# A change to a kernel

A Trainium2 kernel in raw Bass. Each change is traced through the code before it is run; then its result is given, and at the end why.

## The inputs

From the reference program:

~~~python
kernel_name = 'mk_gnn_resnorm_d2_gnn_r32_08b7fe'
_drawn_inputs = setup_inputs
def setup_inputs(seed: int=0):
    np.random.seed(seed)
    _w = jnp.asarray
    def _rec_inputs():
        import jax
        import jax.numpy as jnp
        _gk = jax.random.key(seed)
        x = -0.0002117 + 1 * jax.random.normal(jax.random.fold_in(_gk, 1), (3125, 256), jnp.float32)
        src = jax.random.randint(jax.random.fold_in(_gk, 2), (50000,), 0, 3125, jnp.int32)
        dst = jnp.minimum((3125 * jax.random.uniform(jax.random.fold_in(_gk, 3), (50000,)) ** 2.0).astype(jnp.int32), 99999)
        _o = jnp.argsort(dst, stable=True)
        src = src[_o]
        dst = dst[_o]
        edge_weight = jax.random.uniform(jax.random.fold_in(_gk, 12), (50000,), jnp.float32, 0.0, 1)
        return (x, src, dst, edge_weight)
    x, src, dst, edge_weight = _rec_inputs()
    def _L0_gnn_setup():
        import jax, jax.numpy as jnp
        import numpy as np
        N_NODES = 3125
        N_EDGES = 50000
        IN_FEATS = 256
        OUT_FEATS = 256
        key = jax.random.key(seed)
        k_h, k_norm, k_w, k_b, k_src, k_dst = jax.random.split(key, 6)
        stdv = 1.0 / np.sqrt(OUT_FEATS)
        return {'h': jax.random.normal(k_h, (N_NODES, IN_FEATS), dtype=jnp.float32), 'sym_norm': jax.random.uniform(k_norm, (N_EDGES,), dtype=jnp.float32), 'W': jax.random.uniform(k_w, (IN_FEATS, OUT_FEATS), dtype=jnp.float32, minval=-stdv, maxval=stdv), 'b': jax.random.uniform(k_b, (OUT_FEATS,), dtype=jnp.float32, minval=-stdv, maxval=stdv), 'src': jax.random.randint(k_src, (N_EDGES,), 0, N_NODES, dtype=jnp.int32), 'dst': jax.random.randint(k_dst, (N_EDGES,), 0, N_NODES, dtype=jnp.int32)}
    _L0_gnn_all = _L0_gnn_setup()
    _L0_gnn_in = {k: v for k, v in _L0_gnn_all.items() if k in ('W', 'b')}
    del _L0_gnn_all
    def _L1_gnn_setup():
        import jax, jax.numpy as jnp
        import numpy as np
        N_NODES = 50000
        N_EDGES = 25000
        HIDDEN = 256
        K_HOP = 3
        key = jax.random.key(seed)
        k1, k2, k3, k4 = jax.random.split(key, 4)
        x = jax.random.normal(k1, (N_NODES, HIDDEN), dtype=jnp.float32)
        W = jax.random.normal(k2, (K_HOP, HIDDEN, HIDDEN), dtype=jnp.float32) / jnp.sqrt(HIDDEN).astype(jnp.float32)
        b = jnp.zeros((K_HOP, HIDDEN), dtype=jnp.float32)
        src = jax.random.randint(k3, (N_EDGES,), 0, N_NODES, dtype=jnp.int32)
        dst = jax.random.randint(k4, (N_EDGES,), 0, N_NODES, dtype=jnp.int32)
        return {'x': x, 'W': W, 'b': b, 'src': src, 'dst': dst}
    _L1_gnn_all = _L1_gnn_setup()
    _L1_gnn_in = {k: v for k, v in _L1_gnn_all.items() if k in ('W', 'b')}
    del _L1_gnn_all
    return {'x': x, 'src': src, 'dst': dst, 'edge_weight': edge_weight, 'L0_gnn_W': _L0_gnn_in['W'], 'L0_gnn_b': _L0_gnn_in['b'], 'L1_gnn_W': _L1_gnn_in['W'], 'L1_gnn_b': _L1_gnn_in['b']}
def setup_inputs(seed=0):
    import zlib
    import numpy as np
    out = dict(_drawn_inputs(seed))
    spreads = {'L1_gnn_b': (0.0, 0.1)}
    factors = {'L0_gnn_b': 2.893}
    for name, (base, spread) in spreads.items():
        noise = np.random.default_rng([zlib.crc32(name.encode()), seed]).standard_normal(out[name].shape)
        drawn = base * np.exp(spread * noise) if base else spread * noise
        out[name] = jnp.asarray(drawn.astype(out[name].dtype))
    for name, factor in factors.items():
        out[name] = (out[name] * factor).astype(out[name].dtype)
    return out
~~~

## The kernel

This version passes the check below. Parts that the changes do not touch are left out, as marked.

~~~python
import concourse.bass as bass
from concourse import mybir
from contextlib import ExitStack
F32 = mybir.dt.float32
F16 = mybir.dt.float16
BF16 = mybir.dt.bfloat16
I32 = mybir.dt.int32
ALU = mybir.AluOpType
ACT = mybir.ActivationFunctionType
AX = mybir.AxisListType
P = 128
N, D, E = 3125, 256, 50000
HOPS = 3
NT = -(-N // P)
NLAST = N - (NT - 1) * P
NPAD = NT * P
HALVES = D // P
PARTS = 3
BC = 2
UB = 4
UC = UB * BC
NU = -(-E // (P * UC))
CH = NU * UC
SETS = 2
NPAIRS = NU // 2
assert NU == 2 * NPAIRS + 1
NB = NU * UB
W = 64
WB = 32
WA = 16
ND = 1536
GC = 512
GD = ND // GC
AW = ND + WA
ACCW = NPAD + W
MN = NT * WA
LEAD = 9
DENSE_UNITS = 11
HOP_UNITS = 15
ROW_BLOCKS = 6
FIRST = NU - HOP_UNITS
EVACS = (4, 8, DENSE_UNITS)
CHOOSE = 3
REST = 24
TAILS = {8: (0, 2), 9: (2, 5), 10: (5, 8), 11: (8, 12), 12: (12, 17), 13: (17, 21), 14: (21, REST)}
EARLY_TILES = 8
LATE_UNITS = 12
LOOP_UNITS = NU - LATE_UNITS
LOOP_PAIRS = LOOP_UNITS // 2
assert LOOP_UNITS == 2 * LOOP_PAIRS + 1
LATE_TAILS = {1: (0, 2), 2: (2, 4), 3: (4, 6), 4: (6, 8), 5: (8, 10), 6: (10, 12), 7: (12, 15), 8: (15, 18),
              9: (18, 20), 10: (20, 21), 11: (21, 22)}
LATE_REST = 24
LAG = 3
CHUNKS = -(-E // P)
assert CHUNKS > CH - BC
COUNTED = 3
REST_1 = 22
DEGREES = {6: (0, 8), 10: (8, 16), 11: (16, 19), 12: (19, 21), 13: (21, 22)}
SCALED = [*DEGREES.values(), (REST_1, NT)]
PADU = 2
HEAD = 21
PAD_DST = 8000
EXACT = 256.0
BEHIND = 1
HALF = UB // 2
LINE = 32
def settled(i, b):
    tiles = max([hi for u, (lo, hi) in [*TAILS.items(), *DEGREES.items()] if u <= i], default=0)
    return tiles - 1 if i == HOP_UNITS - 1 and b < HALF else tiles
def needed(u, b):
    late = [hi for i, (lo, hi) in LATE_TAILS.items() if LOOP_UNITS + i <= u + 1]
    return max([settled(u - FIRST, b), *late, (LATE_REST if b >= HALF else LATE_REST - 1) if u == NU - 1 else 0])
def late_tails(i, b):
    lo, hi = LATE_TAILS.get(i, (0, 0))
    return [lo + k for k in range(hi - lo) if k * (2 if hi - lo == 2 else 1) == b]
def tails_in(f, i):
    lo, hi = TAILS.get(i, (0, 0))
    return lo, min(hi, REST_1) if f == 1 else hi
def tails_at(f, i, blocks):
    lo, hi = tails_in(f, i)
    return [lo + k for k in range(hi - lo) if min(k + int(i == DENSE_UNITS), UB - 1) in blocks]
def slots_of(b, u=0):
    return [k for k in range(b * BC, (b + 1) * BC) if u * UC + k < CHUNKS]
NEED_STEPS = [n for n in range(NB) if n == 0 or needed(*divmod(n, UB)) > needed(*divmod(n - 1, UB))]
SPREAD = 16
EPS = 1e-5
def gnn_program(nc, x, src_c, dst_c, wt_c, dst_r, w0, b0, w1, b1, out):
    ctx = ExitStack()
    with ctx:
        def sb(name, shape, dt):
            return ctx.enter_context(nc.sbuf_tensor(name, shape, dt))
        def ps(name, shape):
            return ctx.enter_context(nc.psum_tensor(name, shape, F32))
        def sem(name):
            return ctx.enter_context(nc.semaphore(name))
        cmin_d = nc.dram_tensor("cmin_d", (1, CH), F32).ap()
        stat_d = nc.dram_tensor("stat_d", (3, NB), F32).ap()
        x1_d = nc.dram_tensor("x1_d", (NPAD, D), F32).ap()
        hp_d = [nc.dram_tensor(f"hp_d{i}", (NPAD, PARTS * D), BF16).ap() for i in range(2)]
# ... lines 101 to 109 left out
        KEY, SRCR, LOC, WT, SRCT = range(5)
        srow = sb("srow", [NB // BC, 2 * BC * BC + 3 * BC], F32)
        stat = sb("stat", [P, 3, NB], F32)
        LEAST, BUILT, RANGE = range(3)
# ... lines 114 to 134 left out
        A = sb("A", [P, NT, AW], BF16)
        hp = sb("hp", [P, NT, PARTS, D], BF16)
# ... lines 137 to 142 left out
        IN_ROWS = ROW_BLOCKS * BC * PARTS * D // 2 // D
# ... lines 144 to 148 left out
        def in_hp(shape, dt):
            at[0] = -(-at[0] // LINE) * LINE
            size = 1
            for n in shape[1:]:
                size *= n
            size *= 2 if dt in (F32, I32) else 1
            view = hp_flat[0:shape[0], at[0]:at[0] + size]
            at[0] += size
            return view if dt is BF16 else view.bitcast(dt)
        RD = BC * BC * P
# ... lines 159 to 183 left out
        def row_slot(p, k):
            n = p * UC + k
            return rows_f[:, n * D:n * D + D]
        def row_of(n, k):
            return n % ROW_BLOCKS * BC + k % BC
        norm = sb("norm", [P, 2, NT], F32)
        ring = sb("ring", [P, ACCW], F32)
        indeg = ring[0:1, :]
        viol = sb("viol", [P, 1], F32)
        xp = ring[:, 0:4 * D].rearrange("p (k d) -> p k d", k=4)
        vv = ring[:, 4 * D:8 * D].rearrange("p (k d) -> p k d", k=4)
        xin = ring[:, 8 * D:12 * D].rearrange("p (k d) -> p k d", k=4)
        res = ring[:, 4 * D:12 * D].rearrange("p (k d) -> p k d", k=8)
        xp_mid = edge_mem[:, 0:4 * D].rearrange("p (k d) -> p k d", k=4)
        vv_mid = edge_mem[:, 4 * D:8 * D].rearrange("p (k d) -> p k d", k=4)
        def xp_of(f):
            return xp_mid if 0 < f < HOPS else xp
        def vv_of(f):
            return vv_mid if 0 < f < HOPS else vv
        bst = sb("bst", [P, 4, 6], F32)
        mv = sb("mv", [P, 4, 2], F32)
# ... lines 205 to 211 left out
        def share_bank(f, i):
            return psG if i == 0 else psH
        def share(f, b):
            at = (b % 2) * HALVES * W
            bank = share_bank(f, b // 2) if f or b < 2 else psW[b - 2]
            return bank[:, at:at + HALVES * W].rearrange("p (h d) -> p h d", h=HALVES)
        def share_deg(f, b):
            at = 2 * HALVES * W + (b % 2) * W
            return share_bank(f, b // 2)[0:1, at:at + W]
        s_in = sem("s_in")
        s_inr = sem("s_inr")
        s_src = sem("s_src")
        s_wts = sem("s_wts")
        s_need = sem("s_need")
        s_iota = sem("s_iota")
        s_const = sem("s_const")
        s_hist = sem("s_hist")
        s_srow = sem("s_srow")
        s_sd = sem("s_sd")
        s_cmin = sem("s_cmin")
        s_cbase = sem("s_cbase")
        s_st = sem("s_st")
        s_scal = sem("s_scal")
        s_dve = sem("s_dve")
        s_tick = sem("s_tick")
        s_viol = sem("s_viol")
        s_vsum = sem("s_vsum")
        s_deg = sem("s_deg")
        s_norm = sem("s_norm")
        s_bld = sem("s_bld")
        s_clear = sem("s_clear")
        s_eq = sem("s_eq")
        s_unit = sem("s_unit")
        s_evac = sem("s_evac")
        s_adda = sem("s_adda")
        s_csum = sem("s_csum")
        s_ind = sem("s_ind")
        s_bias = sem("s_bias")
        s_late = sem("s_late")
        s_path = sem("s_path")
        s_turn = sem("s_turn")
        HOP_LANDED = [sem(f"hop_landed{g}") for g in range(ROW_BLOCKS)]
        def landed_by(f, n):
            own = [16 * len(slots_of(m % UB, FIRST + m // UB)) for m in range(n % ROW_BLOCKS, HOP_UNITS * UB, ROW_BLOCKS)]
            return (f - 1) * sum(own) + sum(own[:n // ROW_BLOCKS + 1])
        def phase_sems(f):
            first, last, name = f == 0, f == HOPS, f"f{f}"
            def only(use, what):
                return sem(f"{name}_{what}") if use else None
            return {
                "landed": [[sem(f"{name}_landed{p}_{b}") for b in range(UB)] for p in range(SETS)] if first
                else HOP_LANDED,
                "staged": sem(f"{name}_staged"),
                "hot": sem(f"{name}_hot"),
                "done": sem(f"{name}_done"),
                "added": sem(f"{name}_added"),
                "round": sem(f"{name}_round"),
                "lin": sem(f"{name}_lin"),
                "nrm": sem(f"{name}_nrm"),
                "clear": only(not first, "clear"),
                "degs": only(f == 1, "degs"),
                "dense": only(not first, "dense"),
                "aggr": only(not first, "aggr"),
                "xin": [sem(f"{name}_xin{k}") for k in range(8 if last else 4)] if first or last else None,
                "out": [sem(f"{name}_out{k}") for k in range(4)] if first or last else None,
                "free": only(first or last, "free"),
                "var": only(first or last, "var"),
                "std": only(first or last, "std"),
                "vhi": only(not last, "vhi"),
                "rem": only(not last, "rem"),
                "mid": only(not last, "mid"),
                "low": only(not last, "low"),
                "hpd": only(not last, "hpd"),
            }
        S = [phase_sems(f) for f in range(HOPS + 1)]
        EARLY = {
# ... lines 288 to 294 left out
        LATE = {
# ... lines 296 to 300 left out
        def tile_rows(t):
            return NLAST if t == NT - 1 else P
        def even_parts(t):
            even = tile_rows(t) // SPREAD * SPREAD
            return [r for r in ((0, even), (even, tile_rows(t))) if r[0] < r[1]]
        def rounds_of(eng):
            return eng.value_load(scal[0:1, 0:1], min_val=1, max_val=NPAD // WA + 1)
        def build_pairs_of(eng):
            return eng.value_load(scal[0:1, 1:2], min_val=1, max_val=NPAIRS)
        def loop_pairs_of(eng):
            return eng.value_load(scal[0:1, 2:3], min_val=LOOP_PAIRS, max_val=NPAIRS)
        def loop_units_of(eng):
            return eng.value_load(scal[0:1, 3:4], min_val=LOOP_UNITS - 1, max_val=NU * (NPAD // WA + 1))
        def extra_rounds_of(eng):
            return eng.value_load(scal[0:1, 4:5], min_val=0, max_val=NPAD // WA + 1)
# ... lines 316 to 320 left out
            def pair(m, j, build):
                for p in (1, 0):
                    u = 2 * m + 2 - p
                    use = j * NPAIRS + m if p else j * (NPAIRS + 1) + m + 1
                    unit(u, p, use, j * NU + u, j * nbu + u if build else None, j * (2 * NPAIRS) + u)
# ... lines 326 to 342 left out
        def loop_end(eng):
            return eng.snap(loop_units_of(eng) * UB)
        def free_at(first, q, b):
            return q * UB + UB + b + 1 if first else q * UB + b + 1
        def build_banks(b):
            return [psA[b % 2][:, c * GC:c * GC + MN] for c in range(BC)]
        def col_sum(g):
            return (psA[1][0:1, 0:GC], psA[1][0:1, GC:2 * GC], psH[0:1, 0:GC])[g]
        def lin_bank(f, t):
            if f == 0 and t >= LATE_REST:
                return psW[t % 2][:, 0:D]
            return psA[int(f > 0 and t >= EARLY_TILES)][:, (t % 2) * GC:(t % 2) * GC + D]
        def turned(lo, hi):
            return psA[0][:, GC + lo:GC + hi]
        def psD(g, h):
            return psA[g][:, h * GC:(h + 1) * GC] if g < 2 else psW[h][:, :]
        OPEN0, REST0, CLOSE0 = 7, 8, 6
        PER0 = OPEN0 + REST0 + CLOSE0
        CLEARS = 3
        ADDA = 1 + (UB - 1) * BC
        block = ctx.enter_context(nc.Block())
        @block.sync
        def _(sp):
# ... lines 366 to 381 left out
            for f in range(HOPS + 1):
# ... lines 383 to 387 left out
                def load(t):
                    k, n = t % depth, P if last else tile_rows(t)
                    if t >= depth:
                        sp.wait_ge(s["free"], t - depth + 1)
                    if t == NT - 1 and f == 0:
                        sp.wait_ge(s_const, 2)
                    sp.dma_start(slots[0:n, k, :], source[t * P:t * P + n, :]).then_inc(s["xin"][k], 16)
# ... lines 395 to 397 left out
                for step in range(NT + 3):
                    t = step
                    if (f == 0 or last) and t < NT:
                        if t + depth - 1 < NT:
                            load(t + depth - 1)
                        if f == 0:
                            sp.wait_ge(s["nrm"], t + 1)
                            sp.dma_start(x1_d[t * P:(t + 1) * P, :], xp[:, t % 4, :]).then_inc(s["out"][t % 4], 16)
                        else:
                            sp.wait_ge(s["nrm"], t + 1)
                            for lo, hi in even_parts(t):
                                sp.dma_start(out[t * P + lo:t * P + hi, :],
                                             xp[lo:hi, t % 4, :]).then_inc(s["out"][t % 4], 16)
                    t = step - 3
                    if not last and t >= 0:
                        sp.wait_ge(s["low"], t + 1)
                        sp.dma_start(hp_d[f % 2][t * P:(t + 1) * P, :],
                                     hp[:, t, :, :].rearrange("p k d -> p (k d)")).then_inc(s["hpd"], 16)
                if f == 0 or last:
                    for k in range(4):
# ... lines 418 to 438 left out
            def gather_unit(p, q, j):
                for b in range(UB):
                    pool.wait_ge(S[0]["staged"], (q + SETS * j) * UB + b + 1)
                    pool.sem_inc(s_tick, 1)
                    for c in range(BC):
                        k = b * BC + c
                        at = p * UC + k
                        pool.indirect_dma_start(row_slot(p, k), None, x,
                                                bass.IndirectOffsetOnAxis(ap=stage[:, at:at + 1], axis=0)
                                                ).then_inc(S[0]["landed"][p][b], 16)
# ... lines 449 to 483 left out
                def hop_gather(r, n, k, column):
                    pool.indirect_dma_start(rows[:, row_of(n, k), :], None, hp_d[(f - 1) % 2],
                                            bass.IndirectOffsetOnAxis(ap=column, axis=0)
                                            ).then_inc(r["landed"][n % ROW_BLOCKS], 16)
# ... lines 488 to 509 left out
        def _(act):
            act.wait_ge(s_src, 16)
            nc.scalar.copy(stage[:, :], src[:, 0:SETS * UC]).then_inc(S[0]["staged"], SETS * UB)
            act.wait_ge(s_const, 1)
            nc.scalar.copy(acc[:, :, :].rearrange("p h n -> p (h n)"),
                           zcol[:, 0:1].to_broadcast([P, HALVES * ACCW])).then_inc(S[0]["added"], 1)
            def evacuate(b, n):
                act.wait_ge(s_adda, n * BC + 1)
                for c, bank in enumerate(build_banks(b)):
                    act.wait_ge(s_bld, n * BC + c + 1 + UC)
                    nc.scalar.copy(share_a[:, b * BC + c, :], bank).then_inc(s_evac, 1)
            def stage_block(u, p, b):
                at = p * UC + b * BC
                nc.scalar.copy(stage[:, at:at + BC],
                               src[:, bass.ds(u * UC + b * BC, BC)]).then_inc(S[0]["staged"], 1)
            def first_unit(u, p, use, q, qb, late):
                first = isinstance(u, int)
                for b in range(UB):
                    if b >= BEHIND:
                        stage_next(u, p, q, b - BEHIND)
                    elif not first:
                        stage_next(u - 1, (p - 1) % SETS, q - 1, b + UB - BEHIND)
                    if qb is not None:
                        evacuate(b, qb * UB + b)
                    if b == 0 and not first:
                        columns_of_next(u, p, q)
            def columns_of_next(u, p, q):
                if not isinstance(u, int):
                    act.wait_ge(S[0]["hot"], q * UB)
                nc.scalar.copy(unit_tabs[(p + 1) % SETS][:, :, :].rearrange("p i c -> p (i c)"),
                               edge_mem[:, bass.ds(u * 5 * UC + 5 * UC, 5 * UC)]).then_inc(s_unit, 1)
            def stage_next(u, p, q, b):
                act.wait_ge(S[0]["done"], q * UB + (SETS * UB + b + 1))
                stage_block(u + SETS, p, b)
            def stage_rest(j, loop_groups):
                last = loop_groups * SETS
                for b in range(UB - BEHIND, UB):
                    stage_next(last, 0, j * NU + last, b)
            def clear():
                for bank in (psG, *psW):
                    nc.scalar.copy(bank[:, :], zcol[:, 0:1].to_broadcast([P, GC])).then_inc(s_clear, 1)
            def open_round(j):
                with act.If(j > 0):
                    act.wait_ge(S[0]["round"], j * PER0 + CLOSE0 + 1)
                    act.sem_inc(s_tick, 1)
                    clear()
                    act.wait_ge(S[0]["done"], (j * NU + SETS) * UB)
                    act.wait_ge(S[0]["staged"], j * ((NU + SETS) * UB))
                    act.sem_inc(s_tick, 1)
                    for p in range(SETS):
                        for b in range(UB):
                            stage_block(p, p, b)
                act.wait_ge(s_clear, j * CLEARS + CLEARS)
            def columns_of_first(j):
                act.wait_ge(S[0]["round"], j * PER0 + PER0)
                columns_of_next(0, 0, j * NU)
            clear()
            nc.scalar.copy(A[:, :, :].rearrange("p q d -> p (q d)").bitcast(F32),
                           zcol[:, 0:1].to_broadcast([P, NT * AW // 2])).then_inc(s_adda, 1)
            act.sem_inc(s_adda, ADDA - 1)
            act.sem_inc(s_evac, 2 * BC)
            first_block_loops(act, first_unit, ahead=open_round, after_first=columns_of_first, after_loops=stage_rest)
            act.wait_ge(s_deg, 1)
            nc.scalar.activation(norm[:, 0, :], norm[:, 0, :], ACT.Sqrt).then_inc(s_norm, 1)
            act.wait_ge(s_norm, 1)
            def tail(f, steps):
                s = S[f]
                last = f == HOPS
                xp, vv = xp_of(f), vv_of(f)
                for t in steps:
                    if (f == 0 or last) and t < NT:
                        act.wait_ge(s["var"], t + 1)
                        nc.scalar.activation(sd[:, t % 4:t % 4 + 1], mv[:, t % 4, 1:2], ACT.Sqrt,
                                             bias=epsc[:, 0:1]).then_inc(s["std"], 1)
                    a = t - 1
                    if not last and 0 <= a < NT:
                        act.wait_ge(s["nrm"], a + 1)
                        if a >= 4:
                            act.wait_ge(s["low"], a - 3)
                        scale = norm[:, 0, a:a + 1]
                        nc.scalar.activation(vv[:, a % 4, :], xp[:, a % 4, :], ACT.Relu if f else ACT.Copy,
                                             scale=scale)
                        nc.scalar.activation(hp[:, a, 0, :], xp[:, a % 4, :], ACT.Relu if f else ACT.Copy,
                                             scale=scale).then_inc(s["vhi"], 1)
                    m = t - 2
                    if not last and 0 <= m < NT:
                        act.wait_ge(s["rem"], m + 1)
                        nc.scalar.copy(hp[:, m, 1, :], vv[:, m % 4, :]).then_inc(s["mid"], 1)
                        if f == 0:
                            nc.scalar.copy(acc[:, :, m * P:(m + 1) * P],
                                           zcol[:, 0:1].unsqueeze(2).to_broadcast([P, HALVES, P])
                                           ).then_inc(S[1]["clear"], 1)
            tail(0, range(NT + 2))
            act.wait_ge(s_path, 1)
            extra = extra_rounds_of(act)
            for f in range(1, HOPS + 1):
                s = S[f]
                def stage_early(i, b):
                    nc.scalar.copy(stage[:, b * BC:(b + 1) * BC],
                                   src[:, bass.ds(i * UC + b * BC, BC)]).then_inc(EARLY["staged"], 1)
                with act.If(extra > 0):
                    with act.Fori(0, extra) as j:
                        for b in range(UB):
                            stage_early(0, b)
                        with act.Fori(0, NU) as i:
                            q = extra * ((f - 1) * NU) + j * NU + i
                            for b in range(UB):
                                act.wait_ge(EARLY["landed"][b], (q * 16 + 16) * BC)
                                act.sem_inc(s_tick, 1)
                                stage_early(i + 1, b)
                        act.wait_ge(EARLY["staged"], (extra * ((NU + 1) * (f - 1)) + (j + 1) * (NU + 1)) * UB)
                        act.sem_inc(s_tick, 1)
                for t in range(NT + 2):
                    for g, (lo, hi) in enumerate(SCALED):
                        if f == 1 and lo == t:
                            act.wait_ge(s_deg, g + 2)
                            nc.scalar.activation(norm[:, 1, lo:hi], norm[:, 1, lo:hi], ACT.Sqrt).then_inc(s_norm, 1)
                    tail(f, [t])
        @block.vector
        def _(dve):
            chain = [0]
            def start(ins):
                chain[0] += 1
                ins.then_inc(s_dve, 1)
                return chain[0]
            def link(ins):
                dve.wait_ge(s_dve, start(ins))
            ops = {"ts": nc.vector.tensor_scalar, "tt": nc.vector.tensor_tensor,
                   "stt": nc.vector.scalar_tensor_tensor, "cp": nc.vector.tensor_copy,
                   "red": nc.vector.tensor_reduce, "set": nc.vector.memset,
                   "rec": nc.vector.reciprocal}
            def v(name, *args, **kw):
                link(ops[name](*args, **kw))
            def by_unit(tab):
                return tab[:, :].rearrange("p (u c) -> p u c", c=UC)
            def column(i):
                return edge_tab[:, :, i, :]
            def per_chunk(tab):
                return tab[:, :].unsqueeze(2).to_broadcast([P, NB, BC])
            def per_block(tab):
                return tab[:, :].rearrange("p (b c) -> p b c", c=BC)
# ... lines 651 to 672 left out
            def blocks(tab):
                return tab.rearrange("p (b c) -> p b c", c=BC)
            v("red", chunk_min, rows_v, axis=AX.X, op=ALU.min)
            even = itmp[0:NB // BC, 0:four]
            v("cp", even, chunk_min)
            v("ts", even, even, -2, None, ALU.bitwise_and)
            nc.vector.tensor_copy(chunk_min, even).then_inc(s_srow, 1)
            v("stt", drow[:, :], drow[:, :], float(NPAD), drow[:, :], ALU.is_lt, ALU.mult)
            v("red", chunk_max, rows_v, axis=AX.X, op=ALU.max)
            dve.wait_ge(s_srow, 1)
            v("red", block_min, blocks(chunk_min), axis=AX.X, op=ALU.min)
            v("red", block_range, blocks(chunk_max), axis=AX.X, op=ALU.max)
            v("tt", block_range, block_range, block_min, ALU.subtract)
            v("tt", chunk_max, chunk_max, chunk_min, ALU.subtract)
            v("red", built, blocks(chunk_max), axis=AX.X, op=ALU.max)
            v("ts", built, built, float(W // WA), None, ALU.mult)
            nc.vector.scalar_tensor_tensor(built, block_range, float(W // WB), built, ALU.mult,
                                           ALU.max).then_inc(s_srow, 1)
            dve.wait_ge(s_src, 16)
            dve.wait_ge(s_in, 32)
            v("cp", dst[:, :], dst_i[:, :])
            v("ts", itmp[:, :], src[:, 0:CH], P - 1, None, ALU.bitwise_and)
            v("cp", column(SRCR), by_unit(itmp))
            v("cp", column(WT), by_unit(wt))
# ... lines 697 to 721 left out
            def open_block(j):
                with dve.If(j > 0):
                    first_close(j * NU)
                    run_chain(S[0]["round"], j * PER0, close_first)
                run_chain(S[0]["round"], j * PER0 + CLOSE0, open_first)
                dve.wait_ge(s_clear, j * CLEARS + CLEARS)
                dve.sem_inc(s_tick, 1)
            def plan_late(j):
                run_chain(S[0]["round"], j * PER0 + CLOSE0 + OPEN0, open_rest)
                dve.wait_ge(s_need, len(NEED_STEPS))
                with dve.If(j < 1):
                    for step in plan:
                        link(step())
                    dve.sem_inc(s_scal, 1)
            def run_chain(chained, done, steps):
                for i, make in enumerate(steps):
                    make().then_inc(chained, 1)
                    dve.wait_ge(chained, done + i + 1)
                dve.sem_inc(s_tick, 1)
# ... lines 741 to 743 left out
                def units(tab):
                    return tab[:, cs].rearrange("p (u c) -> p u c", c=UC)
                def by_block(tab):
                    return tab[:, cs].rearrange("p (u b c) -> p u b c", b=UB, c=BC)
# ... lines 748 to 796 left out
            def starts(tab, at, n, most):
                _, regs = nc.values_load_multi_w_load_instructions(
                    tab[0:1, bass.ds(at, n)], engines=[mybir.EngineType.DVE], min_val=0, max_val=most,
                    skip_runtime_bounds_check_because="the starts are clamped to it")
                return regs
            def add_gather(b, gst, q, width):
                dve.wait_ge(S[0]["done"], q * UB + (SETS - 1) * UB + (1 if b < 2 else b) + 1)
                dve.wait_ge(S[0]["added"], q * UB + b + 1)
                win = acc[:, :, bass.ds(gst[b], width)]
                vec.tensor_tensor(win, win, share(0, b)[:, :, 0:width], ALU.add).then_inc(S[0]["added"], 1)
            def add_build(b, c, ast, n):
                dve.wait_ge(s_evac, n * BC + c + 1 + 2 * BC)
                dve.wait_ge(s_adda, n * BC + c + ADDA)
                win = A[:, :, bass.ds(ast[b * BC + c], WA)]
                vec.tensor_tensor(win, win, share_a[:, b * BC + c, :].rearrange("p (q d) -> p q d", d=WA),
                                  ALU.add).then_inc(s_adda, 1)
            def count_late(u, p):
                def spread(tab, n):
                    at = tab[:, bass.ds(u * COUNTED - COUNTED, COUNTED)]
                    return at.unsqueeze(2).to_broadcast([P, COUNTED, n])
                vec.tensor_tensor(hot_l[p][:, :, :], iotr[:, :].unsqueeze(1).to_broadcast([P, COUNTED, P]),
                                  spread(late_r, P), ALU.is_equal)
                vec.tensor_tensor(hot_lq[p][:, :, 0:NT], iotr[:, 0:NT].unsqueeze(1).to_broadcast([P, COUNTED, NT]),
                                  spread(late_q, NT), ALU.is_equal).then_inc(s_late, 1)
            def first_unit(u, p, use, q, qb, late):
# ... lines 822 to 828 left out
                def gather_add(b):
                    if adds:
                        add_gather(b, gst, q, width)
                def build_add(b, c):
                    if builds:
                        add_build(b, c, ast, (qb - 1) * UB + b)
                for b in range(UB):
# ... lines 836 to 840 left out
                    def spread(i, n):
                        return unit_tab[:, i, c0:c0 + BC].unsqueeze(2).to_broadcast([P, BC, n])
# ... lines 843 to 866 left out
                    elif b == 1:
                        build_add(0, 0)
                        gather_add(2)
                        build_add(0, 1)
                        if late is not None:
                            count_late(u, p)
                    elif b == 2:
# ... lines 874 to 877 left out
            def close_build(qb, nbu):
                ast = starts(atab, nbu * UC, UC, ND)
                for b in range(UB):
                    for c in range(BC):
                        add_build(b, c, ast, (qb - 1) * UB + b)
            def first_close(q):
                gst = starts(gtab, NU * UB, UB, NPAD)
                for b in range(UB):
                    add_gather(b, gst, q, W)
# ... lines 887 to 890 left out
            def source_norms():
                dve.wait_ge(s_hist, 1)
                v("ts", norm[:, 0, :], hist, 1.0, None, ALU.max)
                vec.reciprocal(norm[:, 0, :], norm[:, 0, :]).then_inc(s_deg, 1)
                v("red", viol[:, :], hist, axis=AX.X, op=ALU.max)
                vec.tensor_scalar(viol[:, :], viol[:, :], EXACT, None, ALU.is_gt).then_inc(s_viol, 1)
            def first_sparse():
                before = slice(0, FIRST * UB)
                v("tt", bt1[:, before], stat[:, LEAST, before], stat[:, RANGE, before], ALU.add)
                v("red", scf[:, 2:3], bt1[:, before], axis=AX.X, op=ALU.max)
                v("ts", scf[:, 2:3], scf[:, 2:3], float(ND), None, ALU.is_lt)
            def choose_path():
                dve.wait_ge(s_vsum, 1)
                v("ts", thr[:, 1:2], psH[:, P:P + 1], 0.0, None, ALU.is_equal)
                v("ts", thr[:, 0:1], thr[:, 1:2], float(ND), None, ALU.mult)
                v("tt", scf[:, 2:3], scf[:, 2:3], thr[:, 1:2], ALU.mult)
                v("stt", scf[:, 2:3], scf[:, 0:1], 1.0, scf[:, 2:3], ALU.is_equal, ALU.mult)
                v("tt", scf[:, 2:3], scf[:, 2:3], scf[:, 3:4], ALU.mult)
                v("ts", scf[:, 2:3], scf[:, 2:3], -1.0, 1.0, ALU.mult, ALU.add)
                v("tt", scf[:, 2:3], scf[:, 2:3], scf[:, 0:1], ALU.mult)
                vec.tensor_copy(scal[:, 4:5], scf[:, 2:3]).then_inc(s_path, 1)
            def tail(f, steps):
                s = S[f]
                last = f == HOPS
                normed = f == 0 or last
                xp, vv = xp_of(f), vv_of(f)
                for step in steps:
                    t = step
                    if t < NT:
                        k = t % 4
                        dve.wait_ge(s["lin"], t + 1)
                        if t >= 4 and not last:
                            dve.wait_ge(s["vhi"], t - 3)
                        if t >= 4 and normed:
                            dve.wait_ge(s["out"][k], 16 * (t // 4))
                        if f == 0:
                            biased = start(vec.tensor_tensor(xp[:, k, :], lin_bank(0, t), b0s[:, :], ALU.add))
                            dve.wait_ge(s["xin"][k], 16 * (t // 4 + 1))
                            dve.wait_ge(s_dve, biased)
                            vec.scalar_tensor_tensor(xp[:, k, :], xp[:, k, :], 0.0, xin[:, k, :],
                                                     ALU.max, ALU.add).then_inc(s["free"], 1)
                        elif last:
                            for n in range(3) if t == 0 else [t + 2] if t + 2 < NT else []:
                                dve.wait_ge(s["xin"][n % 8], 16 * (n // 8 + 1))
                                vec.tensor_tensor(res[:, n % 8, :], res[:, n % 8, :], b1s[:, HOPS - 1, :],
                                                  ALU.add).then_inc(s_bias, 1)
                            dve.wait_ge(s_bias, t + 1)
                            vec.scalar_tensor_tensor(xp[:, k, :], lin_bank(f, t), norm[:, 1, t:t + 1],
                                                     res[:, t % 8, :], ALU.mult, ALU.add).then_inc(s["free"], 1)
                        else:
                            vec.scalar_tensor_tensor(xp[:, k, :], lin_bank(f, t), norm[:, 1, t:t + 1],
                                                     b1s[:, f - 1, :], ALU.mult, ALU.add).then_inc(s["nrm"], 1)
                    k, kb = t % 4, (t - 1) % 4
                    before = normed and 1 <= t < NT + 1
                    if before:
                        dve.wait_ge(s["std"], t)
                        inverse = start(vec.reciprocal(rs[:, kb:kb + 1], sd[:, kb:kb + 1]))
                    if normed and t < NT:
                        dve.wait_ge(s["free"], t + 1)
                        stats = start(vec.bn_stats(bst[:, k, :], xp[:, k, :]))
                    if before:
                        dve.wait_ge(s_dve, inverse)
                        vec.tensor_scalar(xp[:, kb, :], xp[:, kb, :], mv[:, kb, 0:1], rs[:, kb:kb + 1],
                                          ALU.subtract, ALU.mult).then_inc(s["nrm"], 1)
                    if normed and t < NT:
                        dve.wait_ge(s_dve, stats)
                        vec.bn_aggr(mv[:, k, :], bst[:, k, :]).then_inc(s["var"], 1)
                    t = step - 2
                    if not last and 0 <= t < NT:
                        k = t % 4
                        dve.wait_ge(s["vhi"], t + 1)
                        vec.tensor_tensor(vv[:, k, :], vv[:, k, :], hp[:, t, 0, :],
                                          ALU.subtract).then_inc(s["rem"], 1)
                    t = step - 3
                    if not last and 0 <= t < NT:
                        k = t % 4
                        dve.wait_ge(s["mid"], t + 1)
                        vec.tensor_tensor(hp[:, t, 2, :], vv[:, k, :], hp[:, t, 1, :],
                                          ALU.subtract).then_inc(s["low"], 1)
            select = [
                lambda: vec.tensor_tensor(per_block(dsel), per_block(dst), per_chunk(gbase), ALU.subtract),
                lambda: vec.tensor_scalar(tmp[:, :], dst[:, :], thr[:, 0:1], None, ALU.is_ge),
                lambda: vec.scalar_tensor_tensor(dsel[:, :], dsel[:, :], 1.0, tmp[:, :], ALU.add, ALU.mult),
                lambda: vec.tensor_scalar(dsel[:, :], dsel[:, :], -1.0, None, ALU.add),
                lambda: vec.tensor_copy(gtab[:, UB:UB + NB], gbase[:, :]),
            ]
            reset_gather = [
                lambda: vec.tensor_copy(gbase[:, :], stat[:, LEAST, :])]
            next_gather = [
                lambda: vec.tensor_scalar(gbase[:, :], gbase[:, :], float(W), float(NPAD), ALU.add, ALU.min)]
            park = [lambda: vec.memset(gbase[:, :], float(NPAD))]
            PERH = len(select) + len(next_gather)
            def late_add(i, b, gst):
                n = (1 if b < 2 else b) + 1
                if i == 0:
                    dve.wait_ge(S[0]["done"], end + (2 * UB + n))
                    dve.wait_ge(S[0]["added"], end + (UB + b + 1))
                else:
                    dve.wait_ge(LATE["done"], i * UB - UB + n)
                    dve.wait_ge(LATE["added"], i * UB - UB + b)
                win = acc[:, :, bass.ds(gst[b], W)]
                vec.tensor_tensor(win, win, share(0, b), ALU.add).then_inc(LATE["added"] if i else S[0]["added"], 1)
            for i in range(LATE_UNITS):
                u = LOOP_UNITS + i
                p = u % 2
                if i == 0:
                    gst = starts(gtab, loop_pairs_of(dve) * (2 * UB) + UB, UB, NPAD)
                else:
# ... lines 999 to 1018 left out
                if i == 5:
                    for step in (*reset_gather, *select):
                        link(step())
            gst = starts(late_gtab, LATE_UNITS * UB - UB, UB, NPAD)
            for b in range(UB):
# ... lines 1024 to 1026 left out
            tail(0, range(LATE_REST, NT + 3))
            dve.wait_ge(s_norm, 1)
            dve.wait_ge(s_path, 1)
            extra = extra_rounds_of(dve)
            def hots(r, u, pair):
                at = u * UC + pair * BC
                n = 2 * BC
                vec.tensor_tensor(hot_1[:, pair * BC:pair * BC + n, :],
                                  iotr[:, 0:W].unsqueeze(1).to_broadcast([P, n, W]),
                                  dsel_all[:, bass.ds(at, n)].unsqueeze(2).to_broadcast([P, n, W]),
                                  ALU.is_equal).then_inc(r["hot"], 1)
            def hots_first(r, u):
                for pair in (0, 2):
                    hots(r, u, pair)
            hots_first(S[1], FIRST)
            for k in range(4):
                dve.wait_ge(S[0]["out"][k], 16 * len(range(k, NT, 4)))
            dve.wait_ge(S[0]["low"], NT)
            v("set", indeg[:, ND:], 0.0)
            dve.wait_ge(s_csum, 1)
# ... lines 1047 to 1050 left out
            for f in range(1, HOPS + 1):
                s = S[f]
                def hop_unit(r, u, q, between=None):
                    gst = starts(gtab, u * UB + UB, UB, NPAD)
                    for pair in (0, 2):
                        dve.wait_ge(r["done"], q * UB + UB + pair + 2)
                        for b in (pair, pair + 1):
# ... lines 1058 to 1060 left out
                            if f == 1:
                                dve.wait_ge(r["degs"], q * UB + UB + b)
                                win = indeg[:, bass.ds(gst[b], W)]
                                vec.tensor_tensor(win, win, share_deg(f, b), ALU.add).then_inc(r["degs"], 1)
                        if not isinstance(u, int) or u + 1 < NU:
                            hots(r, u + 1, pair)
                        if between:
                            between(pair)
                def scale(g):
                    lo, hi = SCALED[g]
                    dve.wait_ge(s_turn, g + 1)
                    v("ts", norm[:, 1, lo:hi], turned(lo, hi), 1.0, None, ALU.max)
                    vec.reciprocal(norm[:, 1, lo:hi], norm[:, 1, lo:hi]).then_inc(s_deg, 1)
                def tail_steps(steps):
                    for t in steps:
                        for g, (lo, hi) in enumerate(SCALED):
                            if f == 1 and lo == t:
                                dve.wait_ge(s_norm, g + 2)
                        tail(f, [t])
                def open_adds(r):
                    dve.sem_inc(r["added"], UB)
                    if f == 1:
                        dve.sem_inc(r["degs"], UB)
                def dense_out(g, to):
                    dve.wait_ge(s["added"], to * UB + UB)
                    dve.wait_ge(s["dense"], g + 1)
                    for h in range(HALVES):
                        win = acc[:, h, g * GC:(g + 1) * GC]
                        vec.scalar_tensor_tensor(win, psD(g, h), thr[:, 1:2], win, ALU.mult,
                                                 ALU.add).then_inc(s["aggr"], 1)
                    dve.wait_ge(s["aggr"], (g + 1) * HALVES)
# ... lines 1092 to 1112 left out
                    def between(pair):
                        tail_steps(tails_at(f, i, (UB - 1,) if pair else range(UB - 1)))
                        if f == 1 and pair and i in DEGREES:
                            scale(SCALED.index(DEGREES[i]))
# ... lines 1117 to 1123 left out
        def _(pe):
# ... lines 1125 to 1129 left out
            def first_round(j):
                pe.wait_ge(s_clear, j * CLEARS + CLEARS)
                with pe.If(j > 0):
                    pe.wait_ge(S[0]["added"], j * NU * UB + (UB + 1))
                    pe.sem_inc(s_tick, 1)
            def first_unit(u, p, use, q, qb, late):
                s = S[0]
                first = isinstance(u, int)
                for b in range(UB):
# ... lines 1139 to 1151 left out
                    if not first and b != 1:
                        pe.wait_ge(s["added"], q * UB + (UB - 2 + max(b, 1)))
                    width = W if qb is None else WB
                    for h in range(HALVES):
# ... lines 1156 to 1163 left out
            def lin(f, t, last_step):
                s = S[f]
                if f == 1 and t == 0:
                    pe.wait_ge(s_wts, 64)
                if t >= 2:
                    pe.wait_ge(s["free"] if f in (0, HOPS) else s["nrm"], t - 1)
                for h in range(HALVES):
                    lhs = acc[:, h, t * P:(t + 1) * P]
                    rhs = W1[:, f - 1, h, :] if f else W0[:, h, :]
                    last = mm(lin_bank(f, t), lhs, rhs, start=h == 0, stop=last_step and h == HALVES - 1)
                return last
            def late_block(i, b):
# ... lines 1176 to 1179 left out
                if b != 1 and i == 0:
                    pe.wait_ge(S[0]["added"], end + (2 * UB + max(b, 1) - 2))
                elif b != 1:
                    pe.wait_ge(LATE["added"], i * UB - UB + max(b, 1) + 1)
                for h in range(HALVES):
                    for k in slots:
# ... lines 1186 to 1188 left out
            def column_sums(lo, hi):
                for n in range(lo, hi):
                    g, t = divmod(n, NT)
                    last = mm(col_sum(g), ones_h[:, 0:1], A[:, t, g * GC:(g + 1) * GC],
                              start=t == 0, stop=t == NT - 1)
                return last
# ... lines 1195 to 1225 left out
            for f in range(1, HOPS + 1):
# ... lines 1227 to 1249 left out
                def gather_unit(r, q, e):
                    landed = pe.snap((q * 16 + 16) * BC)
                    for b in range(UB):
                        gather_block(r, q, e, b, landed)
                def dense_tile(n):
                    g, t = divmod(n, NT)
                    if g == 0:
                        pe.wait_ge(prev["low"], t + 1)
                    if n == NT and f == 1:
                        pe.wait_ge(s_ind, 1)
                    if n == NT and f > 1:
                        pe.wait_ge(prev["nrm"], NT)
                    if n == (GD - 1) * NT and f == 1:
                        pe.wait_ge(prev["free"], NT)
# ... lines 1264 to 1284 left out
                def turn(g):
                    lo, hi = SCALED[g]
                    for t in range(lo, hi):
                        last = mm(turned(t, t + 1), indeg[:, t * P:(t + 1) * P], ones[0:1, 0:1], start=True, stop=True)
                    last.then_inc(s_turn, 1)
                for i in range(HOP_UNITS):
# ... lines 1291 to 1305 left out
                    if f == 1 and i in DEGREES:
                        if i < DENSE_UNITS - 1:
                            pe.wait_ge(s["aggr"], HALVES)
                        else:
                            pe.wait_ge(s["nrm"], EARLY_TILES)
                        pe.wait_ge(s["degs"], i * UB + UB)
                        turn(SCALED.index(DEGREES[i]))
# ... lines 1313 to 1318 left out
def kernel(x, src, dst, edge_weight, L0_gnn_W, L0_gnn_b, L1_gnn_W, L1_gnn_b):
# ... lines 1320 to 1322 left out
    def padded(a, fill):
        return np.concatenate([np.asarray(a), np.full(CH * P - E, fill, np.asarray(a).dtype)])
    def columns(a):
        return np.ascontiguousarray(a.reshape(CH, P).T)
# ... lines 1327 to 1339 left out
    ins = [nc.dram_tensor(k + "_in", a.shape, mybir.dt.from_np(a.dtype), kind="ExternalInput").ap()
           for k, a in arrays.items()]
    out = nc.dram_tensor("out_0", (N, D), F32, kind="ExternalOutput").ap()
# ... lines 1343 to 1346 left out
~~~

## The check

Each version is built for the chip and then run in the instruction-level simulator with its race detector on. The run must end, and the outputs must be finite and agree with the reference within bounds. A version can fail by a data race, a semaphore race, a deadlock, NaN or inf, wrong values, a read of memory that it has not written, or a refusal by the build. The simulator fills memory that was never written with NaN and refuses most reads of bytes that still belong to an earlier tile.

## Change 1, to the kernel above

~~~diff
--- before.py
+++ after.py
@@ -587,14 +587,16 @@
                         if a >= 4:
                             act.wait_ge(s["low"], a - 3)
                         scale = norm[:, 0, a:a + 1]
-                        nc.scalar.activation(vv[:, a % 4, :], xp[:, a % 4, :], ACT.Relu if f else ACT.Copy,
-                                             scale=scale)
+                        if a < NT - 1:
+                            nc.scalar.activation(vv[:, a % 4, :], xp[:, a % 4, :], ACT.Relu if f else ACT.Copy,
+                                                 scale=scale)
                         nc.scalar.activation(hp[:, a, 0, :], xp[:, a % 4, :], ACT.Relu if f else ACT.Copy,
                                              scale=scale).then_inc(s["vhi"], 1)
                     m = t - 2
                     if not last and 0 <= m < NT:
                         act.wait_ge(s["rem"], m + 1)
-                        nc.scalar.copy(hp[:, m, 1, :], vv[:, m % 4, :]).then_inc(s["mid"], 1)
+                        if m < NT - 1:
+                            nc.scalar.copy(hp[:, m, 1, :], vv[:, m % 4, :]).then_inc(s["mid"], 1)
                         if f == 0:
                             nc.scalar.copy(acc[:, :, m * P:(m + 1) * P],
                                            zcol[:, 0:1].unsqueeze(2).to_broadcast([P, HALVES, P])
@@ -955,16 +957,28 @@
                     if normed and t < NT:
                         dve.wait_ge(s_dve, stats)
                         vec.bn_aggr(mv[:, k, :], bst[:, k, :]).then_inc(s["var"], 1)
+                    if not last and step == NT:
+                        k = (NT - 1) % 4
+                        dve.wait_ge(s_norm, 1)
+                        dve.wait_ge(s["nrm"], NT)
+                        dve.wait_ge(s["low"], NT - 4)
+                        v("ts", vv[:, k, :], xp[:, k, :], norm[:, 0, NT - 1:NT], 0.0 if f else None, ALU.mult,
+                          *([ALU.max] if f else []))
                     t = step - 2
                     if not last and 0 <= t < NT:
                         k = t % 4
                         dve.wait_ge(s["vhi"], t + 1)
+                        if t == NT - 1:
+                            vec.tensor_tensor(hp[:, t, 1, :], vv[:, k, :], hp[:, t, 0, :],
+                                              ALU.subtract).then_inc(s["mid"], 1)
                         vec.tensor_tensor(vv[:, k, :], vv[:, k, :], hp[:, t, 0, :],
                                           ALU.subtract).then_inc(s["rem"], 1)
                     t = step - 3
                     if not last and 0 <= t < NT:
                         k = t % 4
                         dve.wait_ge(s["mid"], t + 1)
+                        if t == NT - 1:
+                            dve.wait_ge(s["rem"], t + 1)
                         vec.tensor_tensor(hp[:, t, 2, :], vv[:, k, :], hp[:, t, 1, :],
                                           ALU.subtract).then_inc(s["low"], 1)
             select = [
~~~

### Trace

1. The diff, hunk by hunk.
- Hunk 1a, `act` `tail`: the write of `vv[:, a % 4, :]` is now under `if a < NT - 1`. The `hp[:, a, 0, :]` write and its `vhi` increment stay.
- Hunk 1b, `act` `tail`: the copy into `hp[:, m, 1, :]`, with its `mid` increment, is now under `if m < NT - 1`. The wait on `rem` and the f = 0 clear of `acc` stay.
- Hunk 2a, `dve` `tail`, at `step == NT`: waits on `s_norm`, `nrm`, `low`, then a `tensor_scalar` from `xp[:, k, :]` into `vv[:, k, :]`.
- Hunk 2b, `dve`, t = NT - 1: a subtract into `hp[:, t, 1, :]` that increments `mid`, ahead of the subtract that increments `rem`.
- Hunk 2c, `dve`, t = NT - 1: an added wait on `rem` ahead of the `low` subtract.

2. Sizes. N = 3125 and P = 128 give NT = 25, so the tile concerned is 24, in slot 24 % 4 = 0. Step 25 is reached for f = 0 by `tail(0, range(LATE_REST, NT + 3))`, which runs steps 24 to 27. The calls of the later phases for these steps are left out.

3. Hunk 2a: is `xp` slot 0 complete when DVE reads it at step 25? For f = 0, `before` holds at step 25 (1 <= 25 < 26), kb = 24 % 4 = 0, and that `tensor_scalar` takes `nrm` to 25 just above the new block. `dve.wait_ge(s["nrm"], NT)` therefore waits for its completion. For f = 1 and 2, `nrm` reaches 25 at step 24. The data is there, and the wait can be met.

4. Hunk 2a: is `vv` slot 0 free? Its earlier tile is 20. Its ACT copy is followed by mid = 21, and the DVE `low` subtract of step 23 takes `low` to 21. `dve.wait_ge(s["low"], NT - 4)` asks for exactly 21. The write follows both readers.

5. Hunk 2a: operands. `norm[:, 0, 24:25]` is a [P, 1] fp32 scalar in SBUF, and the ACT Sqrt that finishes it increments `s_norm`, waited for with 1. For f = 0 the operation is a multiply; for f = 1, 2 it is a multiply followed by max with 0.0, which matches Relu of a scaled value. `v` waits on `s_dve`, so the later reads of `vv` slot 0 see the result. Legal and ordered.

6. Hunk 1a: does the ACT side still count? At a = 24 ACT waits for nrm >= 25 and low >= 21, writes `hp[:, 24, 0, :]`, and takes `vhi` to 25. The DVE wait vhi >= 25 at step 26 is met. The count holds.

7. Hunk 2b: the first subtract reads `vv` slot 0 and `hp[:, 24, 0, :]` and writes `hp[:, 24, 1, :]` as bf16, the value vv - hi, which is what ACT copied before. The next one overwrites `vv` slot 0 in place. That is a write after a read on one engine; the Trainium skill's VectorE page says a next op does not start until the pipe empties, and its warning concerns reads after writes. No read-after-write lies between the two; whether the write after the read needs a wait is left open here.

8. Hunk 2b: `mid` now has two incrementers, ACT for tiles 0 to 23 and DVE for tile 24. Question: can the DVE increment meet a wait meant for an ACT one? The order of the DVE code in one step is: the part for t = step - 2, then the part for t = step - 3.
- Step 25: t = 23 subtract, rem becomes 24; then t = 22, wait mid >= 23, `low` becomes 23.
- Step 26: t = 24, wait vhi >= 25; the new subtract increments `mid`; the next takes rem to 25; then t = 23, `dve.wait_ge(s["mid"], t + 1)`, i.e. mid >= 24.
- Step 27: t = 24, wait mid >= 25.

So at step 26 the DVE increment is issued before DVE has waited for mid >= 24. The last value it has observed is 23.

9. Does anything else order ACT's increment for tile 23 before the DVE one? In ACT's `tail` step t = 25, a = 24 comes first: the activation that takes `vhi` to 25. Only after it, in the same step, m = 23: `act.wait_ge(s["rem"], m + 1)`, rem >= 24, then `nc.scalar.copy(hp[:, m, 1, :], vv[:, m % 4, :])` with `mid`. The DVE wait vhi >= 25 thus proves the instruction in front of that copy complete, not the copy. The rem >= 24 wait was released by DVE in step 25 and orders ACT behind DVE, the wrong way round. `nrm` and `low` waits concern still earlier work.

10. Consequence, with values: ACT has done tiles 0 to 22, mid = 23. When vhi = 25 arrives, ACT begins the copy for tile 23 while DVE begins the subtract for `hp[:, 24, 1, :]`. Both will increment `mid`. If DVE's lands first, mid = 24 and the wait of step 26 passes. DVE then reads `hp[:, 23, 1, :]` in `vec.tensor_tensor(hp[:, t, 2, :], vv[:, k, :], hp[:, t, 1, :], ...)` while ACT may still be writing it. The wait for 24 can therefore be met by either of two unordered increments. The two operations have the same start signal and are of similar length, 256 elements each, so neither order is excluded. This happens already in f = 0, and again for f = 1 and 2 if their left-out calls run the same steps.

11. Hunk 2c: `dve.wait_ge(s["rem"], t + 1)` at t = 24 asks for rem >= 25, which step 26 supplies; the final mid >= 25 needs all 24 ACT increments and the DVE one, so it is unambiguous. It comes a step too late for the wait of step 26. The `rem` wait does not involve tile 23's copy either.

12. Hunk 1b, remaining: ACT at m = 24 waits for rem >= 25, and for f = 0 clears `acc[:, :, 24 * P:25 * P]` and increments `S[1]["clear"]`, as before. No cycle: DVE needs only vhi 25 from ACT before rem 25. No deadlock appears.

13. Weighing. The values, counts and operands of the moved work agree, and nothing hangs. The one fault is the `mid` wait for 24 at DVE step 26, which the DVE increment for tile 24 or the ACT increment for tile 23 can satisfy. The ambiguity exists on every schedule, since nothing orders the two; the read of a half-written `hp[:, 23, 1, :]` follows from it only when DVE comes first. The forecast is a semaphore race, reported at `mid`, with a data race on `hp` as the next likeliest report.

Verdict before the run: it fails with a semaphore race (chance of passing: 5 in 100).

### Result

The version failed with a semaphore race.

~~~text
SemaphoreRace: DVE (I-6606) waits for semaphore $166 f0_mid >= 24, which can be met by DVE (I-6603) (incremented it to 24) and also by Activation (I-3500) (incremented it to 25): on hardware the wait may pass after either.
~~~

## Trying a fix

Steps 8 to 10 found this fault: I-6606 is step 26's `f0_mid >= 24`, I-6603 the DVE subtract for tile 24, and I-3500 likely ACT's copy for tile 23. Before I-6603, DVE must wait for ACT's 24 increments, which also protects `hp[:, 23, 1, :]`.

~~~diff
--- before.py
+++ after.py
@@ -970,4 +970,5 @@
                         dve.wait_ge(s["vhi"], t + 1)
                         if t == NT - 1:
+                            dve.wait_ge(s["mid"], t)
                             vec.tensor_tensor(hp[:, t, 1, :], vv[:, k, :], hp[:, t, 0, :],
                                               ALU.subtract).then_inc(s["mid"], 1)
~~~

At t = 24 the new wait asks for mid >= 24, which only ACT's tiles 0 to 23 can supply; DVE's increment then comes after them and brings 25. No cycle arises: ACT's copy of tile 23 needs rem >= 24, issued in step 25. The same `tail` serves f = 1 and 2. The remaining risk is a second report, perhaps on the in-place write to `vv` or on left-out lines; passing is likely. Chance of passing: 86 in 100.

The patched version passed the check.

The pass confirms that the race on `mid` is gone and that the new wait brings no deadlock; the patched version was not run on a chip. The patch cures the fault and keeps on DVE the part of tile 24's work that the change moved there. It gives up the overlap of tile 24's two subtracts with ACT's copy of tile 23. No run tested a hunk alone, and the steps that f = 1 and 2 run rest on left-out lines.

## Why change 1 failed

The deciding rule, which the message applies, is that a wait must not be satisfiable by either of two unordered increments. An increment that the wait did not count is safe when it is ordered after the wait or after the increments that the wait counted; here it was ordered after neither. Before the change ACT alone incremented `mid`, tile by tile.

A chip could be harmed: the `low` subtract for tile 23 may read `hp[:, 23, 1, :]` before ACT has written it.

The trace in hindsight. The trace's forecast was right, and steps 8 to 10 decided it. The message confirms for f = 0 that DVE's increment may come first.

Step 7 is false in "a next op does not start until the pipe empties": the same VectorE page adds that a next op that is not held starts earlier. The in-place subtract also stands in the patched version, and its pass settles nothing about the chip.

Step 10 is false in "the same start signal": ACT's copy waits for `rem` >= 24 behind its own activation, and DVE's subtract waits for `vhi` >= 25. Neither order is excluded all the same.

The half-written read of step 10 was not reported separately; the patched version orders that read behind ACT's copy. The f = 1 and 2 part rested on left-out calls, and the message names f0 only.

To carry over. When some increments of a semaphore that every increment raises by 1 move to another engine, check for each wait that every increment it does not count is ordered after that wait, or after the increments that it counts; otherwise such an increment can satisfy the wait in place of a counted one.
